# A change to a kernel

A Trainium2 kernel in raw Bass. Each change is traced through the code before it is run; then its result is given, and at the end why.

## The inputs

From the reference program:

~~~python
kernel_name = 'mk_sandwich_d1_jaxref_r8_d82a95'
~~~

The reference program's inputs, by name, type and shape:

~~~text
L0_attn_hidden_states: float32 [2, 1024, 128]
L0_attn_w_q: float32 [128, 128]
L0_attn_w_k: float32 [128, 128]
L0_attn_w_v: float32 [128, 128]
L0_attn_w_b: float32 [128, 4]
L0_attn_conv_q_w: float32 [128, 4]
L0_attn_conv_k_w: float32 [128, 4]
L0_attn_conv_v_w: float32 [128, 4]
L0_attn_fir1: float32 [128, 1]
L0_attn_fir3: float32 [128, 3]
L0_attn_fir7: float32 [128, 7]
L0_attn_fir15: float32 [128, 15]
L0_attn_fir31: float32 [128, 31]
L0_attn_gate_w1: float32 [156, 256]
L0_attn_gate_b1: float32 [256]
L0_attn_gate_w2: float32 [256, 28]
L0_attn_gate_b2: float32 [28]
L0_attn_norm_w: float32 [32]
L0_attn_w_o: float32 [128, 128]
L0_ffn_Wg: float32 [16, 128]
L0_ffn_W1: float32 [16, 128, 128]
L0_ffn_W2: float32 [16, 64, 128]
L0_ffn_Ws1: float32 [128, 256]
L0_ffn_Ws2: float32 [128, 128]
~~~

## The kernel

This version passes the check below. Parts that the changes do not touch are left out, as marked.

~~~python
import concourse.bass as bass
from concourse import mybir
from contextlib import ExitStack
import numpy as np
NB, SEQ, D = 2, 1024, 128
H, DH, C = 4, 32, 32
TILES = 4
TB = SEQ // TILES
TT = NB * TB
NCH = TB // C
G = NB * NCH
A = 4
Q = TB // A
FIRS = (31, 15, 7, 3)
MS = [(k + 3 + 3) // 4 for k in FIRS]
MX = MS[0]
NS = 7
STREAM = (4, 3, 2, 1, 0, 5, 6)
E, HE, HS = 16, 64, 128
PAIRS = E // 2
LN_EPS, L2_EPS, RMS_EPS, GATE_EPS = 1e-5, 1e-6, 1e-5, 0.02
LEVELS = 5
C_ID = 0
C_ONES = 128
C_I32 = 256
C_LOW = 288
C_UP = 320
C_LEV = 352
C_HEAD = 512
C_SEL = 512 + 1024
C_END = C_SEL + PAIRS * 128
# ... lines 32 to 48 left out
def build(nc, x_dram, w_q, w_k, w_v, w_b, conv_q, conv_k, conv_v, fir1, fir3, fir7, fir15, fir31,
          gate_w1, gate_b1, gate_w2, gate_b2, norm_w, w_o, Wg, W1, W2, Ws1, Ws2, consts, out):
    f32, bf16 = mybir.dt.float32, mybir.dt.bfloat16
    ALU, ACT, AX = mybir.AluOpType, mybir.ActivationFunctionType, mybir.AxisListType
    ctx = ExitStack()
    with ctx:
        def sb(name, shape, dt=f32):
            return ctx.enter_context(nc.sbuf_tensor(name, shape, dt))
        def sem(name):
            return ctx.enter_context(nc.semaphore(name))
        cst = sb("cst", [128, C_HEAD])
# ... lines 60 to 72 left out
        wtap = sb("wtap", [128, 3, 4, 128])
# ... lines 74 to 96 left out
        x_all = sb("x_all", [128, TILES, A, 128])
        st = sb("st", [128, A, 6])
        mv = sb("mv", [128, A, 2])
        rs = sb("rs", [128, 3, 2 * A * H])
        rnT = sb("rnT", [2 * A * H, 128])
        spare = sb("spare", [1, 1])
        xn = sb("xn", [128, A, 128])
        xnT = sb("xnT", [128, NB, 3 + TB])
        kqs = sb("kqs", [128, 2, TT])
        vF = sb("vF", [128, TT])
        vP = sb("vP", [128, TT])
        sq = sb("sq", [128, 2, TT])
        kq = sb("kq", [128, G, 2, C])
        beta = sb("beta", [128, TT])
# ... lines 111 to 114 left out
        LT = sb("LT", [128, G, C])
        X = sb("X", [128, G, C])
        XT = sb("XT", [128, G, C])
        M1 = sb("M1", [128, G, C])
# ... lines 119 to 121 left out
        S = sb("S", [128, 2, NB, DH])
# ... lines 123 to 126 left out
        SM = sb("SM", [128, NS, A, H, DH])
# ... lines 128 to 140 left out
        y1 = sb("y1", [128, A, 128])
        x1 = sb("x1", [128, A, 128])
        x2n = y1
# ... lines 144 to 153 left out
        cwT = sb("cwT", [48, TT], bf16)
        zT = oT
        PS = ctx.enter_context(nc.psum_tensor("PS", [128, 8 * 512], f32))
        def bank(i, n=1):
            return PS[:, 512 * i:512 * (i + n)]
        w_in = sem("w_in")
        w_late = sem("w_late")
# ... lines 161 to 165 left out
        toep_ready = sem("toep_ready")
        dve = sem("dve")
        poolc = sem("poolc")
        names = """xn_ready xnT_ps xnT_ready halo qkv_ps beta_ps kq_silu sq_done silu_done vP_done beta_exp
             v4_halo v4_ready ssq_ps rn_ready rnT_ps rnT_ready rnF_ps kq_ready gram_ps x_ready m1_ps m1_ready
             m2_ps T_ready ks_ps r_ready u_ps u_ready ds_ps s_ready o_ps oF_ready fir_ps fir_out vt_ps vt_out
             dt_ps dt_out mix_in stat_ready statT_ps statT_ready hid_ps hid_ready logit_ps z_ready zabs z_exp
# ... lines 173 to 197 left out
        W_IN, W_LATE = 16 * len(early), 16 * len(late)
# ... lines 199 to 245 left out
        def _(eng):
# ... lines 247 to 251 left out
            def tokens_to_features(k):
                if not isinstance(k, int):
                    eng.wait_ge(s["beta_ps"], k)
                    eng.wait_ge(s["hid_ps"], 2 * k)
                eng.activation(xnT[:, :, 0:3], xnT[:, :, TB:TB + 3], ACT.Copy).then_inc(s["halo"], 1)
                eng.wait_ge(s["xnT_ps"], k + 1)
                eng.wait_ge(s["halo"], k + 1)
                eng.activation(xnT[:, :, 3:3 + TB].rearrange("p b (q a) -> p a q b", a=A),
                               bank(0).rearrange("p (a q b) -> p a q b", a=A, b=NB), ACT.Copy).then_inc(s["xnT_ready"], 1)
            def silus(k):
                eng.wait_ge(s["qkv_ps"], k + 1)
                eng.activation(kqs[:, 0, :], bank(1), ACT.Silu)
                eng.activation(kqs[:, 1, :], bank(2), ACT.Silu).then_inc(s["kq_silu"], 1)
                eng.wait_ge(s["kq_silu"], k + 1)
                eng.activation(sq[:, :, :], kqs[:, :, :], ACT.Square).then_inc(s["sq_done"], 1)
                eng.activation(vF[:, :], bank(3), ACT.Silu).then_inc(s["silu_done"], 1)
                eng.activation(vP[:, :].rearrange("p (a q b) -> p b q a", a=A, b=NB),
                               bank(3).rearrange("p (b q a) -> p b q a", a=A, b=NB), ACT.Silu).then_inc(s["vP_done"], 1)
                eng.wait_ge(s["beta_ps"], k + 1)
                eng.activation(beta[:, :], bank(0), ACT.Tanh, scale=0.5).then_inc(s["beta_exp"], 1)
                eng.activation(v4[:, :, 0:8, :], v4[:, :, Q:Q + 8, :], ACT.Copy).then_inc(s["v4_halo"], 1)
                eng.wait_ge(s["silu_done"], k + 1)
                eng.wait_ge(s["v4_halo"], k + 1)
                for h in range(H):
                    for b in range(4):
                        t = eng.activation(v4[32 * b:32 * b + 32, h, 8:8 + Q, :],
                                           vF[32 * h:32 * h + 32, :].rearrange("p (n q a) -> p q n a", n=NB, a=4)[:, :, :, b],
                                           ACT.Copy)
                t.then_inc(s["v4_ready"], 1)
            def scan_u(k, n):
                eng.wait_ge(s["u_ps"], NCH * k + n + 1)
                eng.activation(u[:, :, :], bank(0)[:, 64:128].rearrange("p (b i) -> p b i", b=NB), ACT.Copy).then_inc(s["u_ready"], 1)
            def fir_out(k, h):
                if h == 0 and not isinstance(k, int):
                    eng.wait_ge(s["mixed"], k)
                eng.wait_ge(s["fir_ps"], 4 * k + h + 1)
                eng.activation(SM[:, 0:4, :, h, :],
                               bank((7, 3)[h % 2]).rearrange("p (s a c) -> p s a c", s=4, a=A),
                               ACT.Copy).then_inc(s["fir_out"], 1)
            def v_stream(k):
                eng.wait_ge(s["vt_ps"], k + 1)
                eng.activation(SM[:, 6, :, :, :].rearrange("p a h c -> p (a h c)"), bank(2), ACT.Copy).then_inc(s["vt_out"], 1)
            def delta_stream(k):
                eng.wait_ge(s["dt_ps"], k + 1)
                eng.activation(SM[:, 5, :, :, :].rearrange("p a h c -> p (a h c)"), bank(3), ACT.Copy).then_inc(s["dt_out"], 1)
            def gate_statistics(k):
                eng.wait_ge(s["statT_ps"], k + 1)
                eng.activation(statT.rearrange("s (b q a) -> s a q b", b=NB, a=A),
                               bank(0)[0:NS * H, :].rearrange("s (a q b) -> s a q b", a=A, b=NB),
                               ACT.Copy, scale=1.0 / DH).then_inc(s["statT_ready"], 1)
            def gate(k):
                for i in range(2):
                    eng.wait_ge(s["hid_ps"], 2 * k + i + 1)
                    eng.activation(hid[:, i, :].rearrange("p (a q b) -> p b q a", a=A, b=NB),
                                   bank(4 + i).rearrange("p (b q a) -> p b q a", a=A, b=NB), ACT.Gelu, bias=gb1[:, i:i + 1]).then_inc(s["hid_ready"], 1)
                eng.wait_ge(s["z_ready"], k + 1)
                eng.activation(za[:, :, :], z[:, :, :], ACT.Abs).then_inc(s["zabs"], 1)
                eng.wait_ge(s["zabs"], k + 1)
                eng.activation(ze[:, :, :], za[:, :, :], ACT.Exp, scale=-1.0).then_inc(s["z_exp"], 1)
                eng.wait_ge(s["z_exp"], k + 1)
                eng.activation(zl[:, :, :], ze[:, :, :], ACT.Ln, bias=one[:, :]).then_inc(s["z_ln"], 1)
            def o_features(k):
                eng.wait_ge(s["oT_ps"], k + 1)
                eng.activation(oT[:, :], bank(6), ACT.Copy).then_inc(s["oT_ready"], 1)
            def x2_features(k):
                eng.wait_ge(s["x2T_ps"], k + 1)
                eng.activation(x2T[:, :], bank(6), ACT.Copy).then_inc(s["x2T_ready"], 1)
            def router_exp(k):
                eng.wait_ge(s["re_in"], k + 1)
                eng.activation(re[:, :, :], rrep[:, :, :], ACT.Exp).then_inc(s["re_out"], 1)
            def expert(k, j):
                n = (PAIRS + 1) * k + j
                eng.wait_ge(s["gate_ps"], n + 1)
                if j >= 2:
                    eng.wait_ge(s["h_ready"], n - 1)
                eng.activation(sg[:, j % 2, :], bank(5), ACT.Silu).then_inc(s["sg_ready"], 1)
            def z_features(k):
                eng.wait_ge(s["z_ps"], (PAIRS + 1) * (k + 1))
                eng.activation(zT[:, :], bank(7), ACT.Copy).then_inc(s["zT_ready"], 1)
            def tile(one_, two):
                if two is not None:
                    gate_statistics(two)
                    gate(two)
                if one_ is not None:
                    tokens_to_features(one_)
                    silus(one_)
                if two is not None:
                    o_features(two)
                if one_ is not None:
                    for h in range(3):
                        fir_out(one_, h)
                if two is not None:
                    x2_features(two)
                    expert(two, 0)
                if one_ is not None:
                    fir_out(one_, 3)
                if two is not None:
                    router_exp(two)
                if one_ is not None:
                    v_stream(one_)
                for n in range(NCH):
                    if one_ is not None:
                        scan_u(one_, n)
                    if two is not None:
                        expert(two, n + 1)
                if two is not None:
                    z_features(two)
                if one_ is not None:
                    delta_stream(one_)
# ... lines 361 to 366 left out
        def _(eng):
            cnt = [0]
            base = [0]
            def carry_wait():
                V.memset(spare[0:1, 0:1], 0.0)
            def link(ins):
                cnt[0] += 1
                ins.then_inc(dve, 1)
                eng.wait_ge(dve, base[0] + cnt[0])
            V = nc.vector
            def bc(ap, n=G):
                return ap.unsqueeze(1).to_broadcast([128, n, 32])
            def inv_sqrt(n):
                v, y, t = rs[:, 0, 0:n], rs[:, 1, 0:n], rs[:, 2, 0:n]
                i32 = mybir.dt.int32
                link(V.tensor_scalar(y.bitcast(i32), v.bitcast(i32), 1, None, ALU.logical_shift_right))
                link(V.tensor_scalar(y.bitcast(i32), y.bitcast(i32), -1.0, float(0x5F3759DF), ALU.mult, ALU.add))
                for _ in range(3):
                    link(V.tensor_tensor(t, y, y, ALU.mult))
                    link(V.scalar_tensor_tensor(out=t, in0=t, scalar=-0.5, in1=v, op0=ALU.mult, op1=ALU.mult))
                    link(V.scalar_tensor_tensor(out=y, in0=t, scalar=1.5, in1=y, op0=ALU.add, op1=ALU.mult))
            def layer_norm(src, dst, ready=None, eps_=LN_EPS):
                for a in range(A):
                    t = V.bn_stats(st[:, a, :], src(a))
                link(t)
                carry_wait()
                for a in range(A):
                    t = V.bn_aggr(mv[:, a, :], st[:, a, :])
                link(t)
                link(V.tensor_scalar(rs[:, 0, 0:A], mv[:, :, 1], eps_, None, ALU.add))
                inv_sqrt(A)
                for a in range(A):
                    t = V.tensor_scalar(dst[:, a, :], src(a), mv[:, a, 0:1], rs[:, 1, a:a + 1],
                                        ALU.subtract, ALU.mult)
                if ready is not None:
                    t.then_inc(ready, 1)
                return t
            eng.wait_ge(w_in, W_IN)
            eng.wait_ge(init, 8)
            V.tensor_copy(identb[:, :], ident)
            V.tensor_copy(wb_rep[:, :, :], wb_raw[:, :].unsqueeze(2).to_broadcast([128, H, 32]))
# ... lines 408 to 426 left out
            def feature_groups(ap):
                return ap.rearrange("p (g i) -> p g i", g=G)
            def norm_x(k):
                xk = lambda a: x_all[:, bass.ds(k, 1), a, :].rearrange("p k d -> p (k d)")
                layer_norm(xk, xn, s["xn_ready"])
            def values_and_beta(k):
                eng.wait_ge(s["silu_done"], k + 1)
                V.transpose(vB[:, :, :], feature_groups(vF[:, :]))
                eng.wait_ge(s["beta_exp"], k + 1)
                link(V.tensor_scalar(beta[:, :], beta[:, :], 0.5, 0.5, ALU.mult, ALU.add))
                V.transpose(betaB[:, :, :], feature_groups(beta[:, :]))
            def inverse_norms(k):
                eng.wait_ge(s["ssq_ps"], k + 1)
                link(V.tensor_scalar(rs[:, 0, :], bank(1)[:, 0:2 * A * H], L2_EPS, None, ALU.add))
                inv_sqrt(2 * A * H)
                V.tensor_copy(rs[:, 2, :], rs[:, 1, :]).then_inc(s["rn_ready"], 1)
                eng.wait_ge(s["rnT_ps"], k + 1)
                V.tensor_copy(rnT[:, :], bank(1)[0:2 * A * H, 128:256]).then_inc(s["rnT_ready"], 1)
            def normalise(k):
                eng.wait_ge(s["rnF_ps"], k + 1)
                for i in range(2):
                    t = V.tensor_tensor(kq[:, :, i, :], feature_groups(kqs[:, i, :]), feature_groups(bank(1 + i)), ALU.mult)
                link(t)
                V.transpose(kB[:, :, :], kq[:, :, 0, :]).then_inc(s["kq_ready"], 1)
            def gram_out(k):
                eng.wait_ge(s["gram_ps"], k + 1)
                for f in range(2):
                    gram = bank(1 + f).rearrange("p (g w i) -> p g w i", g=G // 2, w=2)
                    gs = slice(8 * f, 8 * f + 8)
                    V.tensor_tensor(attnT[:, gs, :], gram[:, :, 1, :], bc(up, 8), ALU.mult)
                    t = V.tensor_tensor(tmpB[:, gs, :], gram[:, :, 0, :], bc(low, 8), ALU.mult)
                link(t)
                link(V.tensor_tensor(Lc[:, :, :], tmpB[:, :, :], betaB[:, :, :], ALU.mult))
                link(V.transpose(LT[:, :, :], Lc[:, :, :]))
                link(V.tensor_tensor(M1[:, :, :], Lc[:, :, :], bc(cst[:, C_LEV:C_LEV + 32]), ALU.mult))
                V.tensor_tensor(X[:, :, :], bc(eye32), M1[:, :, :], ALU.subtract).then_inc(s["x_ready"], 2)
                eng.wait_ge(s["x_ready"], 10 * k + 2)
                V.transpose(XT[:, :, :], X[:, :, :])
            def level_a(k, l):
                lev = cst[:, C_LEV + 32 * l:C_LEV + 32 * l + 32]
                for f in range(2):
                    eng.wait_ge(s["m1_ps"], 8 * k + 2 * (l - 1) + f + 1)
                    V.tensor_tensor(M1[:, 8 * f:8 * f + 8, :], bank(1 + f)[:, 0:256].rearrange("p (g i) -> p g i", g=8),
                                    bc(lev, 8), ALU.mult).then_inc(s["m1_ready"], 1)
            def level_b(k, l):
                for f in range(2):
                    gs = slice(8 * f, 8 * f + 8)
                    eng.wait_ge(s["m2_ps"], 8 * k + 2 * (l - 1) + f + 1)
                    V.tensor_tensor(X[:, gs, :], X[:, gs, :], bank(1 + f)[:, 256:512].rearrange("p (g i) -> p g i", g=8),
                                    ALU.subtract).then_inc(s["x_ready"], 1)
                    eng.wait_ge(s["x_ready"], 10 * k + 2 * l + f + 1)
                    if l < LEVELS - 1:
                        V.transpose(XT[:, gs, :], X[:, gs, :])
                    else:
                        link(V.transpose(XT[:, gs, :], X[:, gs, :]))
                        V.tensor_tensor(XT[:, gs, :], XT[:, gs, :], betaB[:, gs, :], ALU.mult).then_inc(s["T_ready"], 1)
            def scan_r(k, n):
                eng.wait_ge(s["ks_ps"], NCH * k + n + 1)
                V.tensor_tensor(r[:, :, :], vB[:, :, :].rearrange("p (b n) i -> p b n i", b=NB)[:, :, n, :],
                                bank(0)[:, 0:64].rearrange("p (b i) -> p b i", b=NB), ALU.subtract).then_inc(s["r_ready"], 1)
# ... lines 487 to 490 left out
            def stats(i):
                return V.tensor_reduce(out=stat[:, :, i, :], in_=SM[:, i, :, :, :], op=ALU.add, axis=AX.X,
                                       apply_absolute_value=True)
# ... lines 494 to 510 left out
            def delta_statistics(k):
                eng.wait_ge(s["dt_out"], k + 1)
                stats(5).then_inc(s["stat_ready"], 1)
            def logits_out(k):
                eng.wait_ge(s["logit_ps"], k + 1)
                V.tensor_tensor(z[:, :, :], bank(7)[:, 0:A * NS * H].rearrange("p (a n) -> p a n", a=A),
                                gb2[:, :, :].rearrange("p s h -> p (s h)").unsqueeze(1).to_broadcast([128, A, NS * H]), ALU.add).then_inc(s["z_ready"], 1)
            def mix(k):
                eng.wait_ge(s["z_ln"], k + 1)
                link(V.scalar_tensor_tensor(out=z[:, :, :], in0=z[:, :, :], scalar=0.0, in1=zl[:, :, :], op0=ALU.max, op1=ALU.add))
                zf = z[:, :, :].rearrange("p a (s h) -> p a s h", s=NS)
                link(V.tensor_scalar(z[:, :, :], z[:, :, :], GATE_EPS, None, ALU.add))
                link(V.tensor_reduce(out=wsum[:, :, :], in_=z[:, :, :].rearrange("p a (s h) -> p a h s", s=NS), op=ALU.add, axis=AX.X))
                link(V.reciprocal(wsum[:, :, :], wsum[:, :, :]))
                link(V.tensor_tensor(wt[:, :, :, :], zf, wsum[:, :, :].unsqueeze(2).to_broadcast([128, A, NS, H]), ALU.mult))
                def weigh(i, dst):
                    return V.tensor_tensor(dst, SM[:, i, :, :, :],
                                           wt[:, :, i, :].unsqueeze(3).to_broadcast([128, A, H, DH]), ALU.mult)
                weigh(0, acc[:, 0, :, :, :])
                link(weigh(1, prod[:, 1, :, :, :]))
                for i in range(1, NS):
                    t = V.tensor_tensor(acc[:, i % 2, :, :, :], acc[:, (i - 1) % 2, :, :, :], prod[:, i % 2, :, :, :], ALU.add)
                    if i < NS - 1:
                        t = weigh(i + 1, prod[:, (i + 1) % 2, :, :, :])
                    link(t)
                o = acc[:, (NS - 1) % 2, :, :, :]
                pr = prod[:, 0, :, :, :]
                link(V.tensor_tensor(pr, o, o, ALU.mult))
                link(V.tensor_reduce(out=ss[:, :, :], in_=pr, op=ALU.add, axis=AX.X))
                link(V.tensor_scalar(rs[:, 0, 0:A * H], ss[:, :, :].rearrange("p a h -> p (a h)"), 1.0 / DH, RMS_EPS, ALU.mult, ALU.add))
                inv_sqrt(A * H)
                V.tensor_tensor(pr, o, rs[:, 1, 0:A * H].rearrange("p (a h) -> p a h", a=A).unsqueeze(3).to_broadcast([128, A, H, DH]), ALU.mult).then_inc(s["mixed"], 1)
            def residual(k):
                eng.wait_ge(s["y_ps"], k + 1)
                link(layer_norm(lambda a: bank(4)[:, 128 * a:128 * a + 128], y1))
                link(V.tensor_tensor(x1[:, :, :], y1[:, :, :], x_all[:, bass.ds(k, 1), :, :].rearrange("p k a d -> p (k a) d"), ALU.add))
                layer_norm(lambda a: x1[:, a, :], x2n, s["x2_ready"])
            def router(k):
                eng.wait_ge(s["router_ps"], k + 1)
                link(V.tensor_copy(rl[:, :, :], bank(6)[:, 0:A * E].rearrange("p (a e) -> p a e", a=A)))
                carry_wait()
                for a in range(A):
                    t = V.max(top8[:, a, :], rl[:, a, :])
                link(t)
                V.tensor_tensor(rrep[:, :, :], rl[:, :, :], top8[:, :, 0:1].to_broadcast([128, A, E]), ALU.subtract).then_inc(s["re_in"], 1)
                V.tensor_copy(want2[:, :, 0:2], top8[:, :, 0:2])
                link(V.memset(want2[:, :, 2:8], 3.0e38))
                carry_wait()
                for a in range(A):
                    t = V.match_replace(out=cwr[:, 0, a, :], in_to_replace=want2[:, a, :], in_values=rl[:, a, :], imm_value=-3.0e38)
                link(t)
                link(V.tensor_tensor(cwr[:, 1, :, :], rl[:, :, :], cwr[:, 0, :, :], ALU.is_gt))
                eng.wait_ge(s["re_out"], k + 1)
                link(V.tensor_reduce(out=rsum[:, :], in_=re[:, :, :], op=ALU.add, axis=AX.X))
                link(V.reciprocal(rsum[:, :], rsum[:, :]))
                link(V.tensor_tensor(cw[:, :, :], re[:, :, :], cwr[:, 1, :, :], ALU.mult))
                link(V.tensor_tensor(cw[:, :, :], cw[:, :, :], rsum[:, :].unsqueeze(2).to_broadcast([128, A, E]), ALU.mult))
                link(V.tensor_copy(cw3[:, :, 0, :], cw[:, :, :]))
                link(V.tensor_tensor(cwr[:, 0, :, :], cw[:, :, :], cw3[:, :, 0, :], ALU.subtract))
                link(V.tensor_copy(cw3[:, :, 1, :], cwr[:, 0, :, :]))
                link(V.tensor_tensor(cwr[:, 1, :, :], cwr[:, 0, :, :], cw3[:, :, 1, :], ALU.subtract))
                V.tensor_copy(cw3[:, :, 2, :], cwr[:, 1, :, :]).then_inc(s["cw_ready"], 1)
                eng.wait_ge(s["cwT_ps"], k + 1)
                V.tensor_copy(cwT[:, :], bank(6)[0:48, 0:256].bitcast(bf16)).then_inc(s["cwT_ready"], 1)
            def weigh_expert(k, j):
                eng.wait_ge(s["sg_ready"], (PAIRS + 1) * k + j + 1)
                if j > 0:
                    eng.wait_ge(s["wts_ps"], PAIRS * k + j)
                    V.tensor_tensor(sc[:, j % 2, :], sg[:, j % 2, :], bank(6), ALU.mult).then_inc(s["sc_ready"], 1)
            def expert_hidden(k, j):
                n = (PAIRS + 1) * k + j
                if j > 0:
                    eng.wait_ge(s["sc_ready"], PAIRS * k + j)
                eng.wait_ge(s["up_ps"], n + 1)
                a_ = sc if j > 0 else sg
                if j >= 2:
                    carry_wait()
                    eng.wait_ge(s["z_ps"], n - 1)
                V.tensor_tensor(hT[:, j % 2, :], a_[:, j % 2, :], bank(4), ALU.mult).then_inc(s["h_ready"], 1)
            def result(k):
                eng.wait_ge(s["yo_ps"], k + 1)
                link(layer_norm(lambda a: bank(6)[:, 128 * a:128 * a + 128], y1))
                V.tensor_tensor(x_all[:, bass.ds(k, 1), :, :].rearrange("p k a d -> p (k a) d"), y1[:, :, :], x1[:, :, :], ALU.add).then_inc(s["y_ready"], 1)
            def tile(at, one_, two):
                base[0], cnt[0] = at, 0
                if one_ is not None:
                    norm_x(one_)
                if two is not None:
                    logits_out(two)
                    mix(two)
                if one_ is not None:
                    values_and_beta(one_)
                    inverse_norms(one_)
                if two is not None:
                    residual(two)
                if one_ is not None:
                    normalise(one_)
                if two is not None:
                    weigh_expert(two, 0)
                    expert_hidden(two, 0)
                    router(two)
                if one_ is not None:
                    gram_out(one_)
                    for l in range(1, LEVELS):
                        level_a(one_, l)
                        level_b(one_, l)
                for n in range(NCH):
                    if one_ is not None:
                        scan_r(one_, n)
                    if two is not None:
                        weigh_expert(two, n + 1)
                    if one_ is not None:
                        scan_s(one_, n)
                    if two is not None:
                        expert_hidden(two, n + 1)
                    if one_ is not None:
                        statistics(one_, n)
                if one_ is not None:
                    delta_out(one_)
                    delta_statistics(one_)
                if two is not None:
                    result(two)
                return cnt[0]
# ... lines 634 to 641 left out
        def _(eng):
            T = nc.tensor
            eng.wait_ge(w_in, W_IN)
            eng.wait_ge(init, 8)
            def mm(o, lhsT, rhs, start=True, stop=True):
                return T.matmul(o, lhsT, rhs, start=start, stop=stop)
# ... lines 648 to 654 left out
            def carry_wait():
                T.matmul(bank(0)[:, 448:480], identb[:, :], identb[:, 0:32], start=True, stop=True)
            def mm4(o, lhsT, rhs, start=True, stop=True):
                for h in range(H):
                    q = slice(32 * h, 32 * h + 32)
                    t = T.matmul(o[q, :], lhsT[q, :], rhs[q, :], start=start, stop=stop, tile_position=(32 * h, 32 * h))
                return t
# ... lines 662 to 665 left out
            def flat(ap):
                return ap.rearrange("p h c -> p (h c)")
            def x_transposes(k):
                eng.wait_ge(s["xn_ready"], k + 1)
                transposes(0, lambda a: xn[:, a, :]).then_inc(s["xnT_ps"], 1)
            def projections(k):
                eng.wait_ge(s["xnT_ready"], k + 1)
                if not isinstance(k, int):
                    eng.wait_ge(s["vt_out"], k)
                    eng.wait_ge(s["dt_out"], k)
                for j, i in enumerate((1, 0, 2)):
                    for tap in range(4):
                        t = mm(bank(1 + j), wtap[:, i, tap, :], xnT[:, :, tap:tap + TB], start=tap == 0, stop=tap == 3)
                t.then_inc(s["qkv_ps"], 1)
                mm(bank(0), flat(wb_rep[:, :, :]), xnT[:, :, 3:3 + TB]).then_inc(s["beta_ps"], 1)
            def square_sums(k):
                eng.wait_ge(s["sq_done"], k + 1)
                for i in range(2):
                    for a in range(A):
                        c = H * (A * i + a)
                        t = mm(bank(1)[:, c:c + H], sq[:, i, 128 * a:128 * a + 128], cst[:, C_ONES:C_ONES + 128:DH])
                t.then_inc(s["ssq_ps"], 1)
            def norm_rows(k):
                eng.wait_ge(s["rn_ready"], k + 1)
                T.transpose(bank(1)[0:2 * A * H, 128:256], rs[:, 2, :], ident).then_inc(s["rnT_ps"], 1)
                eng.wait_ge(s["vP_done"], k + 1)
                eng.wait_ge(s["rnT_ready"], k + 1)
                for i in range(2):
                    for a in range(A):
                        t = mm(bank(1 + i)[:, 128 * a:128 * a + 128], headsel[:, A * i + a, :], rnT[:, :])
                t.then_inc(s["rnF_ps"], 1)
            def grams(k):
                eng.wait_ge(s["kq_ready"], k + 1)
                carry_wait()
                for g in range(G):
                    t = mm4(PS[:, 512 + 64 * g:512 + 64 * g + 64], kq[:, g, 0, :], kq[:, g, :, :].rearrange("p w i -> p (w i)"))
                t.then_inc(s["gram_ps"], 1)
            def level_a(k, l):
                for f in range(2):
                    eng.wait_ge(s["x_ready"], 10 * k + 2 * (l - 1) + f + 1)
                    carry_wait()
                    for g in range(8):
                        t = mm4(bank(1 + f)[:, 32 * g:32 * g + 32], LT[:, 8 * f + g, :], X[:, 8 * f + g, :])
                    t.then_inc(s["m1_ps"], 1)
            def level_b(k, l):
                for f in range(2):
                    eng.wait_ge(s["m1_ready"], 8 * k + 2 * (l - 1) + f + 1)
                    carry_wait()
                    for g in range(8):
                        t = mm4(bank(1 + f)[:, 256 + 32 * g:256 + 32 * g + 32], XT[:, 8 * f + g, :], M1[:, 8 * f + g, :])
                    t.then_inc(s["m2_ps"], 1)
            def fir(k, h):
                if h == 0 and not isinstance(k, int):
                    eng.wait_ge(s["z_ready"], k)
                if h == 0:
                    eng.wait_ge(s["v4_ready"], k + 1)
                if h == 0 and isinstance(k, int):
                    eng.wait_ge(toep_ready, 1)
                if h >= 2:
                    eng.wait_ge(s["fir_out"], H * k + h - 1)
                for m in range(MX):
                    w = 128 * sum(m < x for x in MS)
                    t = mm(bank((7, 3)[h % 2])[:, 0:w], v4[:, h, 8 - m:8 - m + Q, :].rearrange("p q b -> p (q b)"),
                           toep[m][:, h, :, :, :].rearrange("p s a c -> p (s a c)"), start=m == 0, stop=m == MX - 1)
                t.then_inc(s["fir_ps"], 1)
# ... lines 731 to 756 left out
            def v_tokens(k):
                transposes(2, lambda a: vP[:, 128 * a:128 * a + 128]).then_inc(s["vt_ps"], 1)
            def delta_tokens(k):
                eng.wait_ge(s["oF_ready"], k + 1)
                transposes(3, lambda a: oF[:, 128 * a:128 * a + 128]).then_inc(s["dt_ps"], 1)
# ... lines 762 to 777 left out
            def output_projection(k):
                eng.wait_ge(s["mixed"], k + 1)
                transposes(6, lambda a: flat(prod[:, 0, a, :, :])).then_inc(s["oT_ps"], 1)
                eng.wait_ge(s["oT_ready"], k + 1)
                for a in range(A):
                    t = mm(bank(4)[:, 128 * a:128 * a + 128], oT[:, 128 * a:128 * a + 128], wo[:, :])
                t.then_inc(s["y_ps"], 1)
            def router(k):
                eng.wait_ge(s["x2_ready"], k + 1)
                transposes(6, lambda a: x2n[:, a, :]).then_inc(s["x2T_ps"], 1)
                eng.wait_ge(s["x2T_ready"], k + 1)
                for a in range(A):
                    t = mm(bank(6)[:, E * a:E * a + E], x2T[:, 128 * a:128 * a + 128], wgT[:, :])
                t.then_inc(s["router_ps"], 1)
            def router_weights(k):
                eng.wait_ge(s["cw_ready"], k + 1)
                for a in range(A):
                    t = T.transpose(bank(6)[:, 0:256].bitcast(bf16)[:, 128 * a:128 * a + 128],
                                    cw3[:, a, :, :].rearrange("p c e -> p (c e)"), identb[:, :])
                t.then_inc(s["cwT_ps"], 1)
                eng.wait_ge(s["cwT_ready"], k + 1)
            def expert_gate(k, j):
                if j > 0:
                    eng.wait_ge(s["sg_ready"], (PAIRS + 1) * k + j)
                mm(bank(5), flat(w1[:, j - 1, 1, :, :]) if j else ws1[:, HS:2 * HS], x2T[:, :]).then_inc(s["gate_ps"], 1)
            def expert_weights(k, j):
                if j > 1:
                    eng.wait_ge(s["sc_ready"], PAIRS * k + j - 1)
                mm(bank(6), selb[:, j - 1, :], cwT[:, :]).then_inc(s["wts_ps"], 1)
            def expert_up(k, j):
                if j > 0:
                    eng.wait_ge(s["h_ready"], (PAIRS + 1) * k + j)
                mm(bank(4), flat(w1[:, j - 1, 0, :, :]) if j else ws1[:, 0:HS], x2T[:, :]).then_inc(s["up_ps"], 1)
            def expert_down(k, j):
                eng.wait_ge(s["h_ready"], (PAIRS + 1) * k + j + 1)
                mm(bank(7), w2[:, j - 1, :] if j else ws2[:, :], hT[:, j % 2, :],
                   start=j == 0, stop=j == PAIRS).then_inc(s["z_ps"], 1)
            def expert_tokens(k):
                eng.wait_ge(s["zT_ready"], k + 1)
                transposes(6, lambda a: zT[:, 128 * a:128 * a + 128]).then_inc(s["yo_ps"], 1)
            def tile(one_, two):
                if two is not None:
                    hidden(two)
                    logits(two)
                if one_ is not None:
                    x_transposes(one_)
                    projections(one_)
                    square_sums(one_)
                    fir(one_, 0)
                    fir(one_, 1)
                if two is not None:
                    output_projection(two)
                if one_ is not None:
                    norm_rows(one_)
                    fir(one_, 2)
                if two is not None:
                    router(two)
                    expert_gate(two, 0)
                    expert_up(two, 0)
                if one_ is not None:
                    fir(one_, 3)
                if two is not None:
                    router_weights(two)
                if one_ is not None:
                    grams(one_)
                    for l in range(1, LEVELS):
                        level_a(one_, l)
                        level_b(one_, l)
                    eng.wait_ge(s["T_ready"], 2 * one_ + 2)
                    eng.wait_ge(s["fir_out"], H * one_ + H)
                    v_tokens(one_)
                def filler(i):
                    if two is not None and i == 0:
                        expert_weights(two, n + 1)
                        expert_gate(two, n + 1)
                    elif two is not None and i == 1:
                        expert_up(two, n + 1)
                    elif two is not None:
                        expert_down(two, n)
                for n in range(NCH):
                    if one_ is not None:
                        scan(one_, n, filler)
                    else:
                        for i in range(3):
                            filler(i)
                if two is not None:
                    expert_down(two, PAIRS)
                if one_ is not None:
                    delta_tokens(one_)
                if two is not None:
                    expert_tokens(two)
# ... lines 869 to 874 left out
LOOP_STEPS = 119
_INS = ["hidden_states", "w_q", "w_k", "w_v", "w_b", "conv_q_w", "conv_k_w", "conv_v_w", "fir1", "fir3", "fir7",
        "fir15", "fir31", "gate_w1", "gate_b1", "gate_w2", "gate_b2", "norm_w", "w_o"]
_FFN = ["Wg", "W1", "W2", "Ws1", "Ws2"]
def kernel(**inputs):
# ... lines 880 to 888 left out
    for name, a in arrays.items():
        args.append(nc.dram_tensor(name, a.shape, _mybir.dt.from_np(a.dtype), kind="ExternalInput").ap())
    out = nc.dram_tensor("out", (NB, SEQ, D), _mybir.dt.float32, kind="ExternalOutput").ap()
# ... lines 892 to 895 left out
~~~

## The check

Each version is built for the chip and then run in the instruction-level simulator with its race detector on. The run must end, and the outputs must be finite and agree with the reference within bounds. A version can fail by a data race, a semaphore race, a deadlock, NaN or inf, wrong values, a read of memory that it has not written, or a refusal by the build. The simulator fills memory that was never written with NaN and refuses most reads of bytes that still belong to an earlier tile. The race detector takes semaphore waits and drains, with what follows from them, as order. Queue order serves between TensorE's matmuls and transposes, except in the row-tile case below; on another engine it does not order a compute instruction's write after an earlier compute instruction's read, whatever the distance. It also counts as data races, when nothing orders them, two engines on one PSUM bank and 32-partition quadrant, reads included; two matmuls from different row tiles of one tiling mode into one bank and quadrant; and two Pool instructions in which different Q7 cores both read or both write the same 16 partitions, the cores being counted from each operand's start partition. A wait on an engine's compute instruction covers its earlier compute instructions. Most reads of SBUF or PSUM bytes last written under another tensor's name are refused, padding included.

## Change 1, to the kernel above

~~~diff
--- before.py
+++ after.py
@@ -154,6 +154,7 @@
         cwT = sb("cwT", [48, TT], bf16)
         zT = oT
         PS = ctx.enter_context(nc.psum_tensor("PS", [128, 8 * 512], f32))
+        LEVEL_STEPS = 4 * (LEVELS - 1)
         def bank(i, n=1):
             return PS[:, 512 * i:512 * (i + n)]
         w_in = sem("w_in")
@@ -166,7 +167,7 @@
         toep_ready = sem("toep_ready")
         dve = sem("dve")
         poolc = sem("poolc")
-        names = """xn_ready xnT_ps xnT_ready halo qkv_ps beta_ps kq_silu sq_done silu_done vP_done beta_exp
+        names = """xn_ready xnT_ps xnT_ready halo v_ps kq_ps beta_ps kq_silu sq_done silu_done vP_done beta_exp
              v4_halo v4_ready ssq_ps rn_ready rnT_ps rnT_ready rnF_ps kq_ready gram_ps x_ready m1_ps m1_ready
              m2_ps T_ready ks_ps r_ready u_ps u_ready ds_ps s_ready o_ps oF_ready fir_ps fir_out vt_ps vt_out
              dt_ps dt_out mix_in stat_ready statT_ps statT_ready hid_ps hid_ready logit_ps z_ready zabs z_exp
@@ -258,17 +259,11 @@
                 eng.wait_ge(s["halo"], k + 1)
                 eng.activation(xnT[:, :, 3:3 + TB].rearrange("p b (q a) -> p a q b", a=A),
                                bank(0).rearrange("p (a q b) -> p a q b", a=A, b=NB), ACT.Copy).then_inc(s["xnT_ready"], 1)
-            def silus(k):
-                eng.wait_ge(s["qkv_ps"], k + 1)
-                eng.activation(kqs[:, 0, :], bank(1), ACT.Silu)
-                eng.activation(kqs[:, 1, :], bank(2), ACT.Silu).then_inc(s["kq_silu"], 1)
-                eng.wait_ge(s["kq_silu"], k + 1)
-                eng.activation(sq[:, :, :], kqs[:, :, :], ACT.Square).then_inc(s["sq_done"], 1)
+            def values(k):
+                eng.wait_ge(s["v_ps"], k + 1)
                 eng.activation(vF[:, :], bank(3), ACT.Silu).then_inc(s["silu_done"], 1)
                 eng.activation(vP[:, :].rearrange("p (a q b) -> p b q a", a=A, b=NB),
                                bank(3).rearrange("p (b q a) -> p b q a", a=A, b=NB), ACT.Silu).then_inc(s["vP_done"], 1)
-                eng.wait_ge(s["beta_ps"], k + 1)
-                eng.activation(beta[:, :], bank(0), ACT.Tanh, scale=0.5).then_inc(s["beta_exp"], 1)
                 eng.activation(v4[:, :, 0:8, :], v4[:, :, Q:Q + 8, :], ACT.Copy).then_inc(s["v4_halo"], 1)
                 eng.wait_ge(s["silu_done"], k + 1)
                 eng.wait_ge(s["v4_halo"], k + 1)
@@ -278,6 +273,17 @@
                                            vF[32 * h:32 * h + 32, :].rearrange("p (n q a) -> p q n a", n=NB, a=4)[:, :, :, b],
                                            ACT.Copy)
                 t.then_inc(s["v4_ready"], 1)
+            def silus(k):
+                for i in range(2):
+                    eng.wait_ge(s["kq_ps"], 2 * k + i + 1)
+                    eng.activation(kqs[:, i, :], bank(1 + i), ACT.Silu).then_inc(s["kq_silu"], 1)
+                eng.wait_ge(s["kq_silu"], 2 * k + 2)
+                eng.activation(sq[:, :, :], kqs[:, :, :], ACT.Square).then_inc(s["sq_done"], 1)
+                eng.wait_ge(s["beta_ps"], k + 1)
+                eng.activation(beta[:, :], bank(0), ACT.Tanh, scale=0.5).then_inc(s["beta_exp"], 1)
+            def norms_back(k):
+                eng.wait_ge(s["rnT_ps"], k + 1)
+                eng.activation(rnT[:, :], bank(1)[0:2 * A * H, 128:256], ACT.Copy).then_inc(s["rnT_ready"], 1)
             def scan_u(k, n):
                 eng.wait_ge(s["u_ps"], NCH * k + n + 1)
                 eng.activation(u[:, :, :], bank(0)[:, 64:128].rearrange("p (b i) -> p b i", b=NB), ACT.Copy).then_inc(s["u_ready"], 1)
@@ -304,6 +310,7 @@
                     eng.wait_ge(s["hid_ps"], 2 * k + i + 1)
                     eng.activation(hid[:, i, :].rearrange("p (a q b) -> p b q a", a=A, b=NB),
                                    bank(4 + i).rearrange("p (b q a) -> p b q a", a=A, b=NB), ACT.Gelu, bias=gb1[:, i:i + 1]).then_inc(s["hid_ready"], 1)
+            def softplus(k):
                 eng.wait_ge(s["z_ready"], k + 1)
                 eng.activation(za[:, :, :], z[:, :, :], ACT.Abs).then_inc(s["zabs"], 1)
                 eng.wait_ge(s["zabs"], k + 1)
@@ -334,18 +341,20 @@
                     gate(two)
                 if one_ is not None:
                     tokens_to_features(one_)
+                if two is not None:
+                    softplus(two)
+                if one_ is not None:
+                    values(one_)
                     silus(one_)
                 if two is not None:
                     o_features(two)
                 if one_ is not None:
-                    for h in range(3):
+                    norms_back(one_)
+                    for h in range(H):
                         fir_out(one_, h)
                 if two is not None:
                     x2_features(two)
                     expert(two, 0)
-                if one_ is not None:
-                    fir_out(one_, 3)
-                if two is not None:
                     router_exp(two)
                 if one_ is not None:
                     v_stream(one_)
@@ -385,7 +394,7 @@
                     link(V.tensor_tensor(t, y, y, ALU.mult))
                     link(V.scalar_tensor_tensor(out=t, in0=t, scalar=-0.5, in1=v, op0=ALU.mult, op1=ALU.mult))
                     link(V.scalar_tensor_tensor(out=y, in0=t, scalar=1.5, in1=y, op0=ALU.add, op1=ALU.mult))
-            def layer_norm(src, dst, ready=None, eps_=LN_EPS):
+            def moments(src):
                 for a in range(A):
                     t = V.bn_stats(st[:, a, :], src(a))
                 link(t)
@@ -393,14 +402,16 @@
                 for a in range(A):
                     t = V.bn_aggr(mv[:, a, :], st[:, a, :])
                 link(t)
-                link(V.tensor_scalar(rs[:, 0, 0:A], mv[:, :, 1], eps_, None, ALU.add))
-                inv_sqrt(A)
+                link(V.tensor_scalar(rs[:, 0, 0:A], mv[:, :, 1], LN_EPS, None, ALU.add))
+            def scaled(src, dst):
                 for a in range(A):
                     t = V.tensor_scalar(dst[:, a, :], src(a), mv[:, a, 0:1], rs[:, 1, a:a + 1],
                                         ALU.subtract, ALU.mult)
-                if ready is not None:
-                    t.then_inc(ready, 1)
                 return t
+            def layer_norm(src, dst):
+                moments(src)
+                inv_sqrt(A)
+                return scaled(src, dst)
             eng.wait_ge(w_in, W_IN)
             eng.wait_ge(init, 8)
             V.tensor_copy(identb[:, :], ident)
@@ -428,7 +439,7 @@
                 return ap.rearrange("p (g i) -> p g i", g=G)
             def norm_x(k):
                 xk = lambda a: x_all[:, bass.ds(k, 1), a, :].rearrange("p k d -> p (k d)")
-                layer_norm(xk, xn, s["xn_ready"])
+                layer_norm(xk, xn).then_inc(s["xn_ready"], 1)
             def values_and_beta(k):
                 eng.wait_ge(s["silu_done"], k + 1)
                 V.transpose(vB[:, :, :], feature_groups(vF[:, :]))
@@ -440,8 +451,6 @@
                 link(V.tensor_scalar(rs[:, 0, :], bank(1)[:, 0:2 * A * H], L2_EPS, None, ALU.add))
                 inv_sqrt(2 * A * H)
                 V.tensor_copy(rs[:, 2, :], rs[:, 1, :]).then_inc(s["rn_ready"], 1)
-                eng.wait_ge(s["rnT_ps"], k + 1)
-                V.tensor_copy(rnT[:, :], bank(1)[0:2 * A * H, 128:256]).then_inc(s["rnT_ready"], 1)
             def normalise(k):
                 eng.wait_ge(s["rnF_ps"], k + 1)
                 for i in range(2):
@@ -462,16 +471,17 @@
                 V.tensor_tensor(X[:, :, :], bc(eye32), M1[:, :, :], ALU.subtract).then_inc(s["x_ready"], 2)
                 eng.wait_ge(s["x_ready"], 10 * k + 2)
                 V.transpose(XT[:, :, :], X[:, :, :])
-            def level_a(k, l):
-                lev = cst[:, C_LEV + 32 * l:C_LEV + 32 * l + 32]
-                for f in range(2):
-                    eng.wait_ge(s["m1_ps"], 8 * k + 2 * (l - 1) + f + 1)
-                    V.tensor_tensor(M1[:, 8 * f:8 * f + 8, :], bank(1 + f)[:, 0:256].rearrange("p (g i) -> p g i", g=8),
+            def level(k, i):
+                l, f = 1 + i // 4, i % 2
+                gs = slice(8 * f, 8 * f + 8)
+                n = 8 * k + 2 * (l - 1) + f + 1
+                if i % 4 < 2:
+                    lev = cst[:, C_LEV + 32 * l:C_LEV + 32 * l + 32]
+                    eng.wait_ge(s["m1_ps"], n)
+                    V.tensor_tensor(M1[:, gs, :], bank(1 + f)[:, 0:256].rearrange("p (g i) -> p g i", g=8),
                                     bc(lev, 8), ALU.mult).then_inc(s["m1_ready"], 1)
-            def level_b(k, l):
-                for f in range(2):
-                    gs = slice(8 * f, 8 * f + 8)
-                    eng.wait_ge(s["m2_ps"], 8 * k + 2 * (l - 1) + f + 1)
+                else:
+                    eng.wait_ge(s["m2_ps"], n)
                     V.tensor_tensor(X[:, gs, :], X[:, gs, :], bank(1 + f)[:, 256:512].rearrange("p (g i) -> p g i", g=8),
                                     ALU.subtract).then_inc(s["x_ready"], 1)
                     eng.wait_ge(s["x_ready"], 10 * k + 2 * l + f + 1)
@@ -540,11 +550,21 @@
                 link(V.tensor_scalar(rs[:, 0, 0:A * H], ss[:, :, :].rearrange("p a h -> p (a h)"), 1.0 / DH, RMS_EPS, ALU.mult, ALU.add))
                 inv_sqrt(A * H)
                 V.tensor_tensor(pr, o, rs[:, 1, 0:A * H].rearrange("p (a h) -> p a h", a=A).unsqueeze(3).to_broadcast([128, A, H, DH]), ALU.mult).then_inc(s["mixed"], 1)
-            def residual(k):
-                eng.wait_ge(s["y_ps"], k + 1)
-                link(layer_norm(lambda a: bank(4)[:, 128 * a:128 * a + 128], y1))
-                link(V.tensor_tensor(x1[:, :, :], y1[:, :, :], x_all[:, bass.ds(k, 1), :, :].rearrange("p k a d -> p (k a) d"), ALU.add))
-                layer_norm(lambda a: x1[:, a, :], x2n, s["x2_ready"])
+            def residual(k, step):
+                y = lambda a: bank(4)[:, 128 * a:128 * a + 128]
+                x = lambda a: x1[:, a, :]
+                if step == 0:
+                    eng.wait_ge(s["y_ps"], k + 1)
+                    moments(y)
+                elif step == 1 or step == 4:
+                    inv_sqrt(A)
+                elif step == 2:
+                    link(scaled(y, y1))
+                    link(V.tensor_tensor(x1[:, :, :], y1[:, :, :], x_all[:, bass.ds(k, 1), :, :].rearrange("p k a d -> p (k a) d"), ALU.add))
+                elif step == 3:
+                    moments(x)
+                else:
+                    scaled(x, x2n).then_inc(s["x2_ready"], 1)
             def router(k):
                 eng.wait_ge(s["router_ps"], k + 1)
                 link(V.tensor_copy(rl[:, :, :], bank(6)[:, 0:A * E].rearrange("p (a e) -> p a e", a=A)))
@@ -560,6 +580,7 @@
                     t = V.match_replace(out=cwr[:, 0, a, :], in_to_replace=want2[:, a, :], in_values=rl[:, a, :], imm_value=-3.0e38)
                 link(t)
                 link(V.tensor_tensor(cwr[:, 1, :, :], rl[:, :, :], cwr[:, 0, :, :], ALU.is_gt))
+            def router_shares(k):
                 eng.wait_ge(s["re_out"], k + 1)
                 link(V.tensor_reduce(out=rsum[:, :], in_=re[:, :, :], op=ALU.add, axis=AX.X))
                 link(V.reciprocal(rsum[:, :], rsum[:, :]))
@@ -570,6 +591,7 @@
                 link(V.tensor_copy(cw3[:, :, 1, :], cwr[:, 0, :, :]))
                 link(V.tensor_tensor(cwr[:, 1, :, :], cwr[:, 0, :, :], cw3[:, :, 1, :], ALU.subtract))
                 V.tensor_copy(cw3[:, :, 2, :], cwr[:, 1, :, :]).then_inc(s["cw_ready"], 1)
+            def router_rows(k):
                 eng.wait_ge(s["cwT_ps"], k + 1)
                 V.tensor_copy(cwT[:, :], bank(6)[0:48, 0:256].bitcast(bf16)).then_inc(s["cwT_ready"], 1)
             def weigh_expert(k, j):
@@ -591,6 +613,18 @@
                 eng.wait_ge(s["yo_ps"], k + 1)
                 link(layer_norm(lambda a: bank(6)[:, 128 * a:128 * a + 128], y1))
                 V.tensor_tensor(x_all[:, bass.ds(k, 1), :, :].rearrange("p k a d -> p (k a) d"), y1[:, :, :], x1[:, :, :], ALU.add).then_inc(s["y_ready"], 1)
+            def between_levels(k, i):
+                if i < 6:
+                    residual(k, i)
+                elif i == 7:
+                    router(k)
+                elif i == 8:
+                    weigh_expert(k, 0)
+                    expert_hidden(k, 0)
+                elif i == 9:
+                    router_shares(k)
+                elif i == 12:
+                    router_rows(k)
             def tile(at, one_, two):
                 base[0], cnt[0] = at, 0
                 if one_ is not None:
@@ -599,21 +633,15 @@
                     logits_out(two)
                     mix(two)
                 if one_ is not None:
+                    inverse_norms(one_)
                     values_and_beta(one_)
-                    inverse_norms(one_)
-                if two is not None:
-                    residual(two)
-                if one_ is not None:
                     normalise(one_)
-                if two is not None:
-                    weigh_expert(two, 0)
-                    expert_hidden(two, 0)
-                    router(two)
-                if one_ is not None:
                     gram_out(one_)
-                    for l in range(1, LEVELS):
-                        level_a(one_, l)
-                        level_b(one_, l)
+                for i in range(LEVEL_STEPS):
+                    if one_ is not None:
+                        level(one_, i)
+                    if two is not None:
+                        between_levels(two, i)
                 for n in range(NCH):
                     if one_ is not None:
                         scan_r(one_, n)
@@ -673,10 +701,10 @@
                 if not isinstance(k, int):
                     eng.wait_ge(s["vt_out"], k)
                     eng.wait_ge(s["dt_out"], k)
-                for j, i in enumerate((1, 0, 2)):
+                for n, i in ((3, 2), (1, 1), (2, 0)):
                     for tap in range(4):
-                        t = mm(bank(1 + j), wtap[:, i, tap, :], xnT[:, :, tap:tap + TB], start=tap == 0, stop=tap == 3)
-                t.then_inc(s["qkv_ps"], 1)
+                        t = mm(bank(n), wtap[:, i, tap, :], xnT[:, :, tap:tap + TB], start=tap == 0, stop=tap == 3)
+                    t.then_inc(s["v_ps" if n == 3 else "kq_ps"], 1)
                 mm(bank(0), flat(wb_rep[:, :, :]), xnT[:, :, 3:3 + TB]).then_inc(s["beta_ps"], 1)
             def square_sums(k):
                 eng.wait_ge(s["sq_done"], k + 1)
@@ -700,20 +728,18 @@
                 for g in range(G):
                     t = mm4(PS[:, 512 + 64 * g:512 + 64 * g + 64], kq[:, g, 0, :], kq[:, g, :, :].rearrange("p w i -> p (w i)"))
                 t.then_inc(s["gram_ps"], 1)
-            def level_a(k, l):
-                for f in range(2):
+            def level(k, i):
+                l, f = 1 + i // 4, i % 2
+                if i % 4 < 2:
                     eng.wait_ge(s["x_ready"], 10 * k + 2 * (l - 1) + f + 1)
-                    carry_wait()
-                    for g in range(8):
-                        t = mm4(bank(1 + f)[:, 32 * g:32 * g + 32], LT[:, 8 * f + g, :], X[:, 8 * f + g, :])
-                    t.then_inc(s["m1_ps"], 1)
-            def level_b(k, l):
-                for f in range(2):
+                    lhsT, rhs, at, done = LT, X, 0, "m1_ps"
+                else:
                     eng.wait_ge(s["m1_ready"], 8 * k + 2 * (l - 1) + f + 1)
-                    carry_wait()
-                    for g in range(8):
-                        t = mm4(bank(1 + f)[:, 256 + 32 * g:256 + 32 * g + 32], XT[:, 8 * f + g, :], M1[:, 8 * f + g, :])
-                    t.then_inc(s["m2_ps"], 1)
+                    lhsT, rhs, at, done = XT, M1, 256, "m2_ps"
+                carry_wait()
+                for g in range(8):
+                    t = mm4(bank(1 + f)[:, at + 32 * g:at + 32 * g + 32], lhsT[:, 8 * f + g, :], rhs[:, 8 * f + g, :])
+                t.then_inc(s[done], 1)
             def fir(k, h):
                 if h == 0 and not isinstance(k, int):
                     eng.wait_ge(s["z_ready"], k)
@@ -824,25 +850,24 @@
                     projections(one_)
                     square_sums(one_)
                     fir(one_, 0)
+                if two is not None:
+                    output_projection(two)
+                if one_ is not None:
+                    norm_rows(one_)
                     fir(one_, 1)
-                if two is not None:
-                    output_projection(two)
-                if one_ is not None:
-                    norm_rows(one_)
+                    grams(one_)
                     fir(one_, 2)
-                if two is not None:
-                    router(two)
-                    expert_gate(two, 0)
-                    expert_up(two, 0)
-                if one_ is not None:
                     fir(one_, 3)
-                if two is not None:
-                    router_weights(two)
-                if one_ is not None:
-                    grams(one_)
-                    for l in range(1, LEVELS):
-                        level_a(one_, l)
-                        level_b(one_, l)
+                for i in range(LEVEL_STEPS):
+                    if one_ is not None:
+                        level(one_, i)
+                    if two is not None and i == 6:
+                        router(two)
+                        expert_gate(two, 0)
+                        expert_up(two, 0)
+                    if two is not None and i == 11:
+                        router_weights(two)
+                if one_ is not None:
                     eng.wait_ge(s["T_ready"], 2 * one_ + 2)
                     eng.wait_ge(s["fir_out"], H * one_ + H)
                     v_tokens(one_)
~~~

### Trace

1. The diff in order.
- `LEVEL_STEPS = 4 * (LEVELS - 1)` = 16.
- Semaphore `qkv_ps` becomes `v_ps` and `kq_ps`.
- ScalarE: `silus` splits into `values` (bank 3, vF, vP, v4) and `silus` (banks 1, 2, 0). New `norms_back` (bank 1 to rnT). `softplus` is split from `gate`. The tile order changes.
- VectorE: `layer_norm` splits into `moments`, `inv_sqrt`, `scaled`. The rnT copy leaves `inverse_norms`. `level_a`/`level_b` become `level(k, i)`. `residual` gets steps, and `router` splits into `router`, `router_shares`, `router_rows`. `between_levels` interleaves them.
- TensorE: projections run v, k, q. `level(k, i)` is one step, and the tile order changes, with `router` at i == 6 and `router_weights` at i == 11.

2. Projections. `for n, i in ((3, 2), (1, 1), (2, 0))` puts v in bank 3, k in bank 1 and q in bank 2, as before. `v_ps` rises by 1 per tile and `kq_ps` by 2. ScalarE waits `v_ps >= k + 1`, then `kq_ps >= 2k + 1` and `2k + 2`. For k = 0 these are 1, 1, 2. `kq_silu` now rises twice, and the Square waits `2 * k + 2`. Counts agree.

3. Could bank 3 be overwritten by `fir(one_, 1)` before vF and vP are read? `fir(one_, 0)` waits `v4_ready`, which ScalarE raises after both Silu reads, and fir 1 follows that wait on TensorE. Closed.

4. `norms_back`: ScalarE reads `bank(1)[0:32, 128:256]` after `rnT_ps` and writes rnT at partitions 0 to 31, legal for ScalarE on both sides. TensorE waits `rnT_ready` before its next write to bank 1. Does the next tile's rnT write wait for the readers? The rnT reads lie under `rnF_ps`, which VectorE's `normalise` waits for before later tiles' `xn_ready`, and the next `rnT_ps` follows that. Closed.

5. VectorE's shared `rs`, `mv`, `st`: residual steps 0 to 5 run with `level` steps between them, and `level` touches none of the three. `moments` has three links, `inv_sqrt` eleven, and step 2 links both `scaled` and the add. The residual total is 14 + 1 + 1 + 14 = 30, the same as the old body, and `router` plus `router_shares` keep thirteen. `LOOP_STEPS = 119` therefore needs no change from the printed functions. The write of x2n (= y1) in step 5 comes after the linked add that read y1. Closed.

6. `inverse_norms` now runs before `values_and_beta`. The mix's last product reads `rs[:, 1, 0:16]` unlinked, but the first `link` in `inverse_norms` waits on a later VectorE instruction before `inv_sqrt` writes `rs[:, 1]`. Closed.

7. Does `carry_wait` in `grams` hit bank 0 while ScalarE reads beta from it? `grams` waits `kq_ready`. `normalise` follows `values_and_beta`, which waits `beta_exp`. Closed.

8. Early progress with both tiles live. TensorE's `output_projection(two)` needs `mixed`; VectorE's `mix` needs `z_ln`; ScalarE's `softplus` needs `z_ready` and comes after `tokens_to_features`, which needs only the x transposes issued earlier on TensorE. `fir(one_, 2)` needs `fir_out` 4k + 1, which ScalarE gives after `norms_back`. No cycle here.

9. Level steps, with both tiles live. At i = 0, TensorE waits `x_ready` 10k + 1 (gram_out gives 2) and raises `m1_ps` to 8k + 1; VectorE waits for exactly that. At i = 5, VectorE's `residual(two, 5)` raises `x2_ready`. At i = 6, TensorE issues level 6 and then `router(two)`, which waits `x2_ready`. VectorE has already raised it after its level 5, which needed only TensorE's level 5. ScalarE's `x2_features` follows fir_out 3 and is reachable. Step 6 closes.

10. i = 7 to 9. VectorE's level 7 needs TensorE's level 7, issued after `router`, the gate and the up matmul. Then `router(two)` finds `router_ps`, i = 8 finds `sg_ready` and `up_ps`, and i = 9 waits `re_out`, which ScalarE raises after `expert(two, 0)` and `re_in`. `cw_ready` rises at VectorE's i = 9.

11. i = 11 on TensorE. `if two is not None and i == 11: router_weights(two)`. That function waits `cw_ready`, transposes into bank 6, raises `cwT_ps`, and ends with `eng.wait_ge(s["cwT_ready"], k + 1)`. No hunk touches it, so that wait stays. TensorE therefore stops before i = 12 until `cwT_ready` rises.

12. Who raises `cwT_ready`? Only VectorE's `router_rows`, called from `elif i == 12: router_rows(k)`. In VectorE's tile, `level(one_, i)` comes before `between_levels(two, i)`. Could VectorE get through its own i = 12 first? There l = 1 + 12 // 4 = 4 and f = 0, and 12 % 4 = 0 takes the first branch: `eng.wait_ge(s["m1_ps"], n)` with n = 8k + 2·3 + 0 + 1 = 8k + 7. TensorE has issued the m1 groups of l = 1, 2, 3, two each, so `m1_ps` stands at 8k + 6. The seventh comes from TensorE's level 12, behind the wait in step 11.

13. The circle: TensorE waits `cwT_ready`, raised behind VectorE's wait on `m1_ps` 8k + 7, raised behind TensorE's wait. No other engine raises either semaphore in the printed lines. With `one_` alone or `two` alone it does not occur: without `one_` there is no level wait, and without `two` no `cwT_ready` wait. The loop calls of `tile` are left out, but the symbolic-k branches such as `eng.wait_ge(s["z_ready"], k)` in `fir` and the two-argument tile show that both are live together in the steady state.

14. The remaining place is the scan. `expert_weights(two, 1)` would read cwT after that wait, and `v_tokens` still waits `T_ready` and `fir_out`. Nothing there fails earlier.

15. Weighing: steps 2 to 10 close, so no race is expected before the first overlapped tile. The circle of step 13 is met on every schedule at that tile's twelfth level step. The forecast is a deadlock.

Verdict before the run: it deadlocks (chance of passing: 3 in 100).

### Result

The version deadlocked.

~~~text
DeadlockException: Deadlock detected!
simulate(): machine quiescent with 9 timeline(s) still parked — deadlock:
  Core 0: PE waits for DVE, DVE waits for PE.
  The program has branches, so an instruction said to be still to come may never run.
  Core 0: PE is stuck at I-3651 (RegisterAlu, just before kernel.py:684): cwT_ready (Sem173) is 0 and must be >= 1. DVE I-1376 (TensorCopy, kernel.py:596) would add 1, but comes 1 instruction after I-1374, where DVE is stuck; 1 more instruction would add to it.
  Core 0: DVE is stuck at I-1374 (TensorTensor, kernel.py:481): m1_ps (Sem132) is 14 and must be >= 15. PE I-3233 (Matmult, kernel.py:688) adds 1 on each pass of its loop, and PE is stuck in that loop at I-3651; 7 more instructions would add to it.
  Core 0: SP is stuck at I-4423 (FusedRegOps, just before kernel.py:244): y_ready (Sem183) is 0 and must be >= 1. DVE I-1620 (TensorTensor, kernel.py:615) would add 1, but comes 129 instructions after I-1374, where DVE is stuck; 1 more instruction would add to it.
  Core 0: PL is stuck at I-165 (TensorTensor, kernel.py:231): vt_out (Sem147) is 1 and must be >= 2. ACT I-417 (Activation, kernel.py:299) would add 1, but ACT is stuck at it.
  Core 0: ACT is stuck at I-417 (Activation, kernel.py:299): vt_ps (Sem146) is 1 and must b
~~~

## Trying a fix

Step 13 found this circle. With one_ = 1 and two = 0, PE's cwT_ready 0 < 1 is the wait in router_weights, and DVE's m1_ps 14 < 15 is 8k + 7. The repair must place router_rows before VectorE's level 12, hence at i == 11. The message is cut.

~~~diff
--- before.py
+++ after.py
@@ -624,5 +624,5 @@
                 elif i == 9:
                     router_shares(k)
-                elif i == 12:
+                elif i == 11:
                     router_rows(k)
             def tile(at, one_, two):
~~~

VectorE's level 11 needs only TensorE's level 11, issued before router_weights. cw_ready has risen at i == 9, so cwT_ps arrives, the copy raises cwT_ready, and TensorE reaches level 12. router_rows has no link, so LOOP_STEPS holds, and bank 6 keeps its semaphore order. The remaining risk is a race or wait in left-out scan lines that the deadlock hid; that weighs little. Chance of passing: 89 in 100.

The patched version passed the check.

The pass confirms that the circle is open and that no other fault was hidden behind it in the simulator; the patched version was not run on a chip. It cures the fault and keeps the interleaving, but TensorE's level 12 still waits for the cwT copy. "The repair must place router_rows before VectorE's level 12" is too strict: TensorE's `cwT_ready` wait could instead move to `expert_weights` for j = 1. "hence at i == 11" is too narrow, as i == 10 also comes after `cw_ready`. The first rests on the scan lines that are left out.

## Why change 1 failed

The rule comes from the code: where each of two in-order engines blocks ahead of the instruction that the other awaits, and nothing else raises the awaited counts, neither wait can be met. Before the change, VectorE's whole `router`, cwT copy included, preceded `gram_out`, and TensorE's `router_weights` preceded `grams`. A chip would hang too, since the Trainium skill's page on debugging hangs lists unsatisfiable semaphore waits as a cause.

The trace in hindsight. The forecast was right, and by the real cause. Steps 11 to 13 decided it.

One clause is too narrow: step 8 says that `tokens_to_features` needs only the x transposes, but for a symbolic k it also waits for `beta_ps` k and `hid_ps` 2k. With k = 1 these come from the tile before and from `hidden(two)`, which TensorE runs ahead of the x transposes, so the step's conclusion stands. Step 15's "twelfth level step" fits only TensorE, which stops after its level of index 11, the twelfth in count; VectorE stops at index 12, the thirteenth. The link counts recount as stated: 3 + 11 + 2 + 3 + 11 = 30 for the residual, and 5 + 8 = 13 for the two router parts.

Step 13 inferred from the printed branches that both halves run together, as the loop's calls are left out; the message confirms it. The race closures of steps 3 to 7 are not contradicted by the patched version, which keeps those lines.

To carry over. When work of two tiles is interleaved step by step on two engines, compare at each step index whether one engine's blocking wait comes before its next issue while the other engine's signal for it comes after a wait on that same issue. A wait left at the end of a moved helper needs this check too.
